# A change to a kernel

A Trainium2 kernel in raw Bass. Each change is traced through the code before it is run; then its result is given, and at the end why.

## The inputs

From the reference program:

~~~python
kernel_name = 'mk_recurrent_d1_jaxref_r8_3ca12a'
~~~

The reference program's inputs, by name, type and shape:

~~~text
L0_attn_x: float32 [8, 512, 128]
L0_attn_ln1_w: float32 [128]
L0_attn_ln1_b: float32 [128]
L0_attn_in_proj_w: float32 [644, 128]
L0_attn_conv_w: float32 [384, 4]
L0_attn_conv_b: float32 [384]
L0_attn_dt_bias: float32 [4]
L0_attn_A_log: float32 [4]
L0_attn_D: float32 [4]
L0_attn_norm_w: float32 [256]
L0_attn_out_proj_w: float32 [128, 256]
L0_attn_ln2_w: float32 [128]
L0_attn_ln2_b: float32 [128]
L0_attn_mlp_w1: float32 [512, 128]
L0_attn_mlp_b1: float32 [512]
L0_attn_mlp_w2: float32 [128, 512]
L0_attn_mlp_b2: float32 [128]
L0_ffn_n1_w: float32 [128]
L0_ffn_n2_w: float32 [128]
L0_ffn_wq: float32 [128, 128]
L0_ffn_wk: float32 [128, 128]
L0_ffn_wv: float32 [128, 128]
L0_ffn_wo: float32 [128, 128]
L0_ffn_qn_w: float32 [8]
L0_ffn_kn_w: float32 [8]
L0_ffn_gate_w: float32 [4, 128]
L0_ffn_e0_up: float32 [256, 128]
L0_ffn_e0_down: float32 [128, 256]
L0_ffn_e1_w1: float32 [256, 128]
L0_ffn_e1_w2: float32 [256, 128]
L0_ffn_e1_down: float32 [128, 256]
L0_ffn_e2_l1: float32 [256, 128]
L0_ffn_e2_l2: float32 [256, 256]
L0_ffn_e2_l3: float32 [256, 256]
L0_ffn_e2_l4: float32 [128, 256]
L0_ffn_e3_down: float32 [128, 128]
L0_ffn_e3_up: float32 [256, 128]
L0_ffn_e3_out: float32 [128, 256]
~~~

## The kernel

This version passes the check below. Parts that the changes do not touch are left out, as marked.

~~~python
from contextlib import ExitStack
import concourse.bass as bass
from concourse import mybir
F32 = mybir.dt.float32
F32R = mybir.dt.float32r
BF16 = mybir.dt.bfloat16
ALU = mybir.AluOpType
ACT = mybir.ActivationFunctionType
AX = mybir.AxisListType
P = 128
B, L, D = 8, 512, 128
T = L // P
NH, HP, NS = 4, 64, 64
DI = NH * HP
CONV = DI + 2 * NS
TAPS = 4
AH, HD = 16, 8
# ... lines 18 to 32 left out
DT_STEPS = 19
# ... lines 34 to 53 left out
def build(nc, x, weights, vectors, rows, consts, out):
    with ExitStack() as ctx:
        def sb(name, shape, dt=F32):
            return ctx.enter_context(nc.sbuf_tensor("sb_" + name, shape, dt))
# ... lines 58 to 60 left out
        def signal(name, per_round, ahead=0):
            sem = ctx.enter_context(nc.semaphore(name))
            per[sem.name], lead[sem.name] = per_round, ahead
            made.append(sem)
            return sem
        def at(sem, r, k):
            return (r + 2 + lead[sem.name]) * per[sem.name] + k
# ... lines 68 to 71 left out
        ident = cst[:, 0:P]
        upto = cst[:, P:2 * P]
        after = cst[:, 2 * P:3 * P]
        ones = cst[:, 3 * P:4 * P]
        future = cst[:, 4 * P:5 * P]
        before = cst[:, 5 * P:5 * P + 16].rearrange("p (e f) -> p e f", e=E)
        identb = sb("identb", [P, P], BF16)
        maskb = sb("maskb", [P, P], BF16)
# ... lines 80 to 82 left out
        neg_a = sb("neg_a", [P, NH])
# ... lines 84 to 93 left out
        xaT = sb("xaT", [P, L])
        xbT = sb("xbT", [P, L])
# ... lines 96 to 103 left out
        qT = sb("qT", [P, G, L], F32R)
        kT = sb("kT", [P, G, L], F32R)
# ... lines 106 to 108 left out
        mT = sb("mT", [16, 2, L], F32R)
        pr = sb("pr", [P, 4, 2, L])
        oT = sb("oT", [P, 2, L])
        rden = sb("rden", [P, T, 4])
        ao = sb("ao", [P, T, D])
        aoT = sb("aoT", [P, L])
        xc = sb("xc", [P, 3, L + 3])
        cv = sb("cv", [P, 3, L])
        cm = sb("cm", [P, L])
        xact = sb("xact", [P, 3, L])
        cT = sb("cT", [P, L])
        zraw = sb("zraw", [P, T, DI + NH])
        zs = zraw[:, :, 0:DI]
        sp = sb("sp", [P, 10, T, NH])
# ... lines 123 to 130 stand in the diff
        xw = sb("xw", [P, 2, DI])
        btok = sb("btok", [P, 2, NS])
        hst = sb("hst", [P, DI])
# ... lines 134 to 139 left out
        yT = sb("yT", [P, 2, L])
        x1 = sb("x1", [P, T, D])
        x1n = sb("x1n", [P, T, D])
        x1T = sb("x1T", [P, L])
# ... lines 144 to 150 left out
        xfT = sb("xfT", [P, L])
        gt = sb("gt", [P, 12, T, E])
        g1 = sb("g1", [P, 4, T])
        gq = sb("gq", [P, 2, T, E, E])
# ... lines 155 to 164 stand in the diff
        S_all = ps("S", [P, 4, L])
        S = [S_all[:, 2 * i:2 * i + 2, :] for i in range(2)]
        R = [ps(f"R{i}", [P, L]) for i in range(4)]
# ... lines 168 to 180 left out
        pool_set = signal("pool_set", 0)
        dve_set = signal("dve_set", 0)
        act_set = signal("act_set", 0)
        pool_passed = signal("pool_passed", 0)
# ... lines 185 to 198 left out
        up_ps = signal("up_ps", 19)
        qkT_ps = signal("qkT_ps", 2 * G)
        s_ps = signal("s_ps", G * UNITS)
        mT_ps = signal("mT_ps", G // 2)
# ... lines 203 to 208 stand in the diff
        hn_ps = signal("hn_ps", T - 1)
        yT_ps = signal("yT_ps", T)
        mlp_ps = signal("mlp_ps", 1)
# ... lines 212 to 230 left out
        mT_sb = signal("mT_sb", G // 2)
        act_up = signal("act_up", 17)
        conv_act = signal("conv_act", 1)
# ... lines 234 to 239 stand in the diff
        yss_sb = signal("yss_sb", T)
        yT_sb = signal("yT_sb", T)
        xaT_sb = signal("xaT_sb", 1, 1)
# ... lines 243 to 259 left out
        kT_sb = signal("kT_sb", G)
        conv_dve = signal("conv_dve", TAPS - 1)
        mx_sb = signal("mx_sb", G * UNITS)
# ... lines 263 to 268 stand in the diff
        xn_sb = signal("xn_sb", 1)
        xdt_sb = signal("xdt_sb", T)
        gm_sb = signal("gm_sb", T)
# ... lines 272 to 277 left out
        dve_sems = made[:]
        made.clear()
        x1b_sb = signal("x1b_sb", 1)
# ... lines 281 to 287 stand in the diff
        dt_sb = signal("dt_sb", DT_STEPS)
        pool_sems = made[:]
        block = ctx.enter_context(nc.Block())
# ... lines 291 to 297 left out
        def _(sp_e):
            for sem in (x_loaded, xres_loaded, c_moved, *m_moved, out_stored):
                sp_e.sem_inc(sem, per[sem.name])
# ... lines 301 to 306 left out
            sp_e.sem_inc(xres_loaded, 16)
            sp_e.sem_inc(out_stored, 16)
# ... lines 309 to 313 left out
            def rnd(r, tail, head, nxt):
# ... lines 315 to 318 left out
                if head:
# ... lines 320 to 323 left out
                    sp_e.sem_inc(sp_passed, 1)
# ... lines 325 to 327 left out
                    sp_e.sem_inc(sp_passed, 1)
# ... lines 329 to 349 left out
        def _(pe):
            def mm(o, lhsT, rhs, start=True, stop=True):
                return pe.matmul(o, lhsT, rhs, start=start, stop=stop, skip_group_check=True)
# ... lines 353 to 377 left out
            def max_scores(r, m):
                g, u = m // UNITS, m % UNITS
                if m == 3 * UNITS:
                    pe.wait_ge(dec_sb, at(dec_sb, r, 1))
# ... lines 382 to 404 left out
            def exp_scores(r, e):
# ... lines 406 to 412 left out
                for at_col, n in UNIT[u]:
                    for b in range(2):
                        j = 32 * heads_of(u)[b]
                        o = mm(S[pair_of_exp(e)][:, b, at_col:at_col + n], kT[j:j + 32, g, L - n:L - n + P],
                               qT[j:j + 32, g, L - n:L])
                o.then_inc(e_ps, 1)
            def exp_scores_of_four(r, e):
# ... lines 420 to 425 left out
                for at_col, n in UNIT[u]:
                    for j in range(4):
                        o = mm(bank(j)[:, at_col:at_col + n], kT[32 * j:32 * j + 32, g, L - n:L - n + P],
                               qT[32 * j:32 * j + 32, g, L - n:L])
                o.then_inc(e_ps, 2)
            def weigh_values(r, e):
# ... lines 432 to 439 left out
                for at_col, n in UNIT[u]:
                    i = T - n // P
                    for j in range(4):
                        o = mm(R[0][32 * j:32 * j + 32, i * P:L], va[:, i, 4 * g + j, :],
                               pr[:, (e + j // 2) % 4, j % 2, at_col:at_col + n], i == 0, i == T - 1)
                o.then_inc(pv_ps, 2)
            def turn_values(r, g):
                pe.wait_ge(oT_sb, at(oT_sb, r, g + 1))
                pe.wait_ge(yz_sb, at(yz_sb, r, g + 1))
                for t in range(T):
                    i = pe.transpose(R[3][:, t * P:(t + 1) * P], oT[:, g % 2, t * P:(t + 1) * P], ident)
                i.then_inc(ot_ps, 1)
            def cumulate(r):
                pe.wait_ge(dt_sb, at(dt_sb, r, DT_STEPS))
                pe.wait_ge(mx_sb, at(mx_sb, r, 3 * UNITS))
                flat = dta[:].rearrange("p c h -> p (c h)")
# ... lines 456 to 470 stand in the diff
                pe.wait_ge(c_moved, at(c_moved, r, 16))
                if c == 0:
# ... lines 473 to 475 left out
                for n in range(3):
                    pe.transpose(R[2][:, n * P:(n + 1) * P], xact[:, n, s], ident)
                mm(R[2][:, 3 * P:4 * P], xact[:, 2, s], cT[:, s]).then_inc(xt_ps, 1)
            def scan_outputs(r, c):
# ... lines 480 to 484 left out
                else:
                    pe.wait_ge(h_sb, at(h_sb, r, 2 * c - 1))
                    pe.wait_ge(ao_sb, at(ao_sb, r, 2 * c))
                    mm(R[3][:, DI:2 * DI], cT[:, s], hst[:], True, False)
                for n in range(2):
                    mm(R[3][:, n * P:(n + 1) * P], xact[:, n, s], diag_d[:, n, :], c == 0 and n == 0, False)
                for h in range(NH):
                    i = mm(R[3][:, h * HP:(h + 1) * HP], wm[:, c % 2, h, :],
                           xdt[:, c % 2, h * HP:(h + 1) * HP], False, True)
                i.then_inc(y_ps, 1)
            def new_state(r, c):
# ... lines 496 to 500 left out
                mm(R[1][0:NS, 0:DI], btok[:, c % 2, :], xw[:, c % 2, :]).then_inc(hn_ps, 1)
            def turn_y(r, c):
                pe.wait_ge(yz_sb, at(yz_sb, r, c + 1))
                pe.wait_ge(gm_sb, at(gm_sb, r, c + 1))
                for n in range(2):
                    i = pe.transpose(R[2][:, n * P:(n + 1) * P], yz[:, c % 2, n * P:(n + 1) * P], ident)
                i.then_inc(yT_ps, 1)
            def ring_free(r, k):
# ... lines 509 to 516 left out
                elif k - 4 <= 14:
                    pe.wait_ge(act_up, at(act_up, r, k - 3))
                elif k - 4 == 15:
                    pe.wait_ge(mT_sb, at(mT_sb, r, 1))
                elif k - 4 in (16, 17):
                    pe.wait_ge(act_up, at(act_up, r, k - 4))
# ... lines 523 to 526 left out
                else:
                    pe.wait_ge(act_up, at(act_up, r, 17))
            def up(r, k, name, n, src, ins=None):
                ring_free(r, k)
                if ins is not None:
                    pe.wait_ge(act_up, at(act_up, r, ins))
# ... lines 533 to 536 left out
                for kk, (a, b) in enumerate(zip(lhs, src)):
                    i = mm(R[k % 4][:, :], a, b, kk == 0, kk == len(src) - 1)
                i.then_inc(up_ps, 1)
            def experts_down(r, t, head):
                ring_free(r, 22 + t)
# ... lines 542 to 547 stand in the diff
                               w2(name, OC)[:, n, :], n == 0, n == 1)
                i.then_inc(moe_ps, 1)
            def project_x(r, n):
                pe.wait_ge(qkv_sb, at(qkv_sb, r, n + 1))
                mm(bank(n), w("x")[:, n * P:(n + 1) * P], xaT[:]).then_inc(xbc_ps, 1)
            def project_z(r, n):
# ... lines 554 to 558 left out
                mm(bank(t)[:, 0:DI + NH], xaT[:, t * P:(t + 1) * P], w("zdt")).then_inc(z_ps, 1)
            def dense(o, n):
                for _ in range(n):
                    mm(o, ident, cst[:, 0:256])
            def stage_b(r, tail, head):
# ... lines 564 to 566 left out
                if tail:
                    pe.wait_ge(yT_sb, at(yT_sb, r, 0))
                    for t in range(T):
                        for n in range(2):
                            i = mm(R[2][:, t * P:(t + 1) * P], yT[:, n, t * P:(t + 1) * P],
# ... lines 572 to 575 left out
                    for t in range(T):
                        i = pe.transpose(R[3][:, t * P:(t + 1) * P], oT[:, 1, t * P:(t + 1) * P], ident)
                    i.then_inc(ot3_ps, 1)
                if head:
                    pe.wait_ge(xbT_sb, at(xbT_sb, r, 0))
                    pe.wait_ge(p_sb, at(p_sb, r, 0))
                    for t in range(T):
                        mm(bank(t)[:, 0:3 * D], xbT[:, t * P:(t + 1) * P], w("qkv")).then_inc(qkv_ps, 1)
# ... lines 584 to 654 left out
                if tail:
                    up(r, 6, "e2b", 0, [h2a[:, 0], h2a[:, 1]], 3)
                    up(r, 7, "w1", 1, [x1T[:]])
                m_group(1, 0)
                if tail:
                    up(r, 8, "e2b", 1, [h2a[:, 0], h2a[:, 1]])
# ... lines 661 to 680 left out
                if tail:
# ... lines 682 to 684 left out
                    else:
                        pe.wait_ge(act_up, at(act_up, r, 12))
                    mm(R[19 % 4][:, :], w("e1b")[:, P:2 * P], xfT[:]).then_inc(up_ps, 1)
                if tail:
                    ring_free(r, 20)
                    pe.wait_ge(act_up, at(act_up, r, 14))
                    for t in range(T):
                        for n in range(4):
                            i = mm(R[0][:, t * P:(t + 1) * P], hm[:, n, t * P:(t + 1) * P],
                                   w("w2")[:, n * D:(n + 1) * D], n == 0, n == 3)
                    i.then_inc(mlp_ps, 1)
                if head:
                    cumulate(r)
# ... lines 698 to 703 stand in the diff
                if tail:
                    experts_down(r, 1, head)
                if head:
# ... lines 707 to 746 left out
                weigh_values(r, G * UNITS - 2)
            for sem in pe_sems:
                pe.sem_inc(sem, per[sem.name])
# ... lines 750 to 757 stand in the diff
            stage_b(-1, False, True)
            stage_a(-1)
            pe.wait_ge(wt_loaded, 16)
# ... lines 761 to 765 left out
        def _(act):
            def evac_qkv(r):
# ... lines 768 to 770 left out
                for t in range(T):
                    act.wait_ge(qkv_ps, at(qkv_ps, r, t + 1))
                    act.activation(qk[:, t].rearrange("p a h d -> p (a h d)"), bank(t)[:, 0:2 * D], ACT.Copy,
                                   scale=ratio[:, t:t + 1])
                    act.activation(va[:, t, :, 0:HD],
                                   bank(t)[:, 2 * D:3 * D].rearrange("p (h d) -> p h d", h=AH),
                                   ACT.Copy, scale=ratio[:, t:t + 1]).then_inc(qkv_sb, 1)
# ... lines 778 to 789 left out
            def evac_y(r, c):
                act.wait_ge(yT_ps, at(yT_ps, r, c + 1))
                act.wait_ge(op_ps, at(op_ps, r, 1))
                for n in range(2):
                    i = act.activation(yT[:, n, c * P:(c + 1) * P], R[2][:, n * P:(n + 1) * P], ACT.Copy,
                                       scale=vec[:, V_NORM + n:V_NORM + n + 1])
                i.then_inc(yT_sb, 1)
            def evac_a(r):
                act.wait_ge(xaT_ps, at(xaT_ps, r, 1))
                act.wait_ge(z_ps, at(z_ps, r, T))
                act.activation(xaT[:], R[1][:, :], ACT.Identity, bias=vec[:, V_LN1B:V_LN1B + 1],
                               scale=vec[:, V_LN1W:V_LN1W + 1]).then_inc(xaT_sb, 1)
            def evac_b(r):
                act.wait_ge(qkv_ps, at(qkv_ps, r, T))
                act.activation(xbT[:], R[1][:, :], ACT.Copy,
                               scale=vec[:, V_N1W:V_N1W + 1]).then_inc(xbT_sb, 1)
            def hidden(r, k, dst, func, bias=0.0):
                act.wait_ge(up_ps, at(up_ps, r, k + 1 if k < 15 else k))
                act.activation(dst, R[k % 4][:, :], func, bias=bias).then_inc(act_up, 1)
            def inverse_root(r, src, steps, sig, scale, which):
                act.activation(steps[:, 0, :], src, ACT.Ln, scale=scale,
                               bias=eps[:, which:which + 1]).then_inc(sig, 1)
                act.wait_ge(sig, at(sig, r, 1))
                act.activation(steps[:, 1, :], steps[:, 0, :], ACT.Exp, scale=-0.5).then_inc(sig, 1)
# ... lines 814 to 817 left out
            def evac_xc(r, n):
                act.wait_ge(xbc_ps, at(xbc_ps, r, n + 1))
                act.activation(xc[:, n, 3:L + 3], bank(n), ACT.Copy).then_inc(xc_sb, 1)
            def evac_z(r, n):
                t = (3, 0, 1, 2)[n]
                act.wait_ge(z_ps, at(z_ps, r, n + 1))
                act.activation(zraw[:, t, :], bank(t)[:, 0:DI + NH], ACT.Copy).then_inc(z_sb, 1)
            def stage_b(r, tail, head):
# ... lines 826 to 844 left out
                if head:
                    act.wait_ge(ssqk_sb, at(ssqk_sb, r, 1))
                    act.activation(rqk[:, 1], rqk[:, 0], ACT.Ln, scale=1.0 / HD,
                                   bias=eps[:, 1:2]).then_inc(rqk_sb, 1)
                    act.wait_ge(rqk_sb, at(rqk_sb, r, 1))
                    act.activation(rqk[:, 2], rqk[:, 1], ACT.Exp, scale=-0.5).then_inc(rqk_sb, 1)
# ... lines 851 to 866 left out
                if tail:
                    act.wait_ge(xfT_ps, at(xfT_ps, r, 1))
                    act.activation(xfT[:], R[0][:, :], ACT.Copy,
                                   scale=vec[:, V_N2W:V_N2W + 1]).then_inc(xfT_sb, 1)
                    act.wait_ge(x1T_ps, at(x1T_ps, r, 1))
                    act.activation(x1T[:], R[1][:, :], ACT.Identity, bias=vec[:, V_LN2B:V_LN2B + 1],
                                   scale=vec[:, V_LN2W:V_LN2W + 1]).then_inc(x1T_sb, 1)
                if head:
# ... lines 875 to 878 left out
                    for g in range(G):
                        act.wait_ge(qkT_ps, at(qkT_ps, r, 2 * g + 1))
                        act.activation(qT[:, g, :], bank(2 * g % 4), ACT.Copy).then_inc(qT_sb, 1)
                        if g == 1:
                            act.wait_ge(spa_sb, at(spa_sb, r, 3))
                            act.wait_ge(dt_sb, at(dt_sb, r, 0))
                            act.activation(sp[:, 2], sp[:, 1], ACT.Exp, scale=-1.0).then_inc(spe_sb, 1)
# ... lines 886 to 889 left out
                    act.activation(cv[:, 0], xc[:, 0, TAPS - 1:TAPS - 1 + L], ACT.Identity,
                                   bias=vec[:, V_CONVB:V_CONVB + 1],
                                   scale=vec[:, V_CONVW + TAPS - 1:V_CONVW + TAPS]).then_inc(conv_act, 1)
                elif tail:
                    gate_exp(r)
                if tail:
                    act.wait_ge(moe_ps, at(moe_ps, r, 0))
                    act.wait_ge(pv_ps, at(pv_ps, r, 0))
                    act.wait_ge(seg_ps, at(seg_ps, r, 0))
# ... lines 899 to 930 left out
            def exponentiate(r, e):
# ... lines 932 to 934 left out
                act.activation(pr[:, e % 4, :, 0:n], S[pair_of_exp(e)][:, :, 0:n], ACT.Exp).then_inc(p_sb, 1)
            def negative_exp(r):
                act.wait_ge(moe_sb, at(moe_sb, r, T * E))
                act.wait_ge(og_sb, at(og_sb, r, 0))
                act.activation(gs[:], x2[:], ACT.Exp, scale=-1.0).then_inc(gs_sb, 1)
# ... lines 940 to 946 left out
            def stage_a(r, tail):
                act.preload_act_table_set(EXP_LN)
                act.wait_ge(cum_ps, at(cum_ps, r, 1))
# ... lines 950 to 952 left out
                act.activation(dec[:].rearrange("p a c h -> p (a c h)"), S[0][:, 0, 0:48],
                               ACT.Exp).then_inc(dec_sb, 1)
# ... lines 955 to 960 stand in the diff
                        evac_values(r, g - 1)
                    if u == (2 if g == 0 else 1):
                        act.wait_ge(seg_ps, at(seg_ps, r, g + 1))
# ... lines 964 to 978 left out
            for sem in act_sems:
                act.sem_inc(sem, per[sem.name])
            for sem in (ry_sb, r2_sb, r3_sb, aoT_sb, x2ss_sb, xfT_sb, x1T_sb, gexp_sb, act_up, gs_sb):
# ... lines 982 to 987 stand in the diff
            evac_b(-2)
            stage_b(-1, False, True)
# ... lines 990 to 999 left out
        def _(dve):
# ... lines 1001 to 1003 left out
            def values(r, g, turned, done):
# ... lines 1005 to 1009 left out
                tt(ao[:, :, 32 * g:32 * g + 32].rearrange("p t (j d) -> p t j d", j=4),
                   view[:, :, :, 0:HD], rden[:].unsqueeze(3).broadcast_to([P, T, 4, HD]),
                   ALU.mult).then_inc(done, 1)
            def maxima(r, m):
                g, u = m // UNITS, m % UNITS
                heads = heads_of(u) if g < 3 else heads_of(u + 1)
                found = S[u % 2 if g < 3 else 0]
                dve.wait_ge(s_ps, at(s_ps, r, m + 1))
                for at_col, n in UNIT[u]:
                    o = dve.tensor_reduce(mx[:, n // P - 1, g, heads[0]:heads[1] + 1],
                                          found[:, :, at_col:at_col + n], AX.X, ALU.max, negate=True)
                o.then_inc(mx_sb, 1)
            def split_maxima(r, g):
# ... lines 1023 to 1026 left out
                tt(mhl[:, :, g, :, 1], mx[:, :, g, :], mhl[:, :, g, :, 0],
                   ALU.subtract).then_inc(mhl_sb, 1)
            def conv_tap(r, n, k):
# ... lines 1030 to 1033 left out
                stt(out=cv[:, n], in0=xc[:, n, k:k + L], scalar=vcol(V_CONVW + TAPS * n + k), in1=cv[:, n],
                    op0=ALU.mult, op1=ALU.add).then_inc(conv_dve, 1)
            def stats(r):
# ... lines 1037 to 1041 left out
                dve.sem_inc(dve_passed, 1)
# ... lines 1043 to 1052 left out
            def gate_logits(r):
# ... lines 1054 to 1066 left out
                dve.tensor_reduce(g1[:, 0, :], gt[:, 3], AX.X, ALU.max).then_inc(gate_sb, 1)
                yield
                dve.wait_ge(gate_sb, at(gate_sb, r, 5))
                tt(gt[:, 4], gt[:, 3], g1[:, 0, :].unsqueeze(2).broadcast_to([P, T, E]),
                   ALU.subtract).then_inc(gate_sb, 1)
                yield
            def gate_weights(r):
                prob = gt[:, 6]
                dve.wait_ge(gexp_sb, at(gexp_sb, r, 1))
                dve.tensor_reduce(g1[:, 1, :], gt[:, 5], AX.X, ALU.add).then_inc(wts_sb, 1)
# ... lines 1077 to 1096 left out
                tt(gq[:, 0], gq[:, 0], gq[:, 1], ALU.add).then_inc(wts_sb, 1)
                yield
                dve.wait_ge(wts_sb, at(wts_sb, r, 7))
                dve.tensor_reduce(gt[:, 7], gq[:, 0], AX.X, ALU.add).then_inc(wts_sb, 1)
# ... lines 1101 to 1106 left out
                dve.tensor_reduce(g1[:, 3, :], gt[:, 8], AX.X, ALU.add).then_inc(wts_sb, 1)
                yield
                dve.wait_ge(wts_sb, at(wts_sb, r, 10))
                ts(g1[:, 1, :], g1[:, 3, :], 1e-8, None, ALU.add).then_inc(wts_sb, 1)
# ... lines 1111 to 1118 left out
            def step_ratio(r):
                dve.wait_ge(spe_sb, at(spe_sb, r, 1))
                dve.wait_ge(dt_sb, at(dt_sb, r, 0))
                ts(sp[:, 3], sp[:, 2], 2.0, None, ALU.add).then_inc(rec_sb, 1)
                yield
                dve.wait_ge(rec_sb, at(rec_sb, r, 1))
                dve.reciprocal(sp[:, 4], sp[:, 3]).then_inc(rec_sb, 1)
                yield
            def stage_b(r, tail, head):
                if tail:
# ... lines 1129 to 1133 left out
                    for t in range(T):
                        stt(out=x1[:, t, :], in0=R[2][:, t * P:(t + 1) * P], scalar=ry[:, 1, t:t + 1],
                            in1=xn[:, t, :], op0=ALU.mult, op1=ALU.add).then_inc(x1_sb, 1)
                if tail:
# ... lines 1138 to 1142 left out
                    dve.sem_inc(dve_passed, 1)
# ... lines 1144 to 1146 left out
                if head:
                    dve.wait_ge(sq_sb, at(sq_sb, r, 1))
                    dve.tensor_reduce(rqk[:, 0], sq[:].rearrange("p t a h d -> p (t a h) d"), AX.X,
                                      ALU.add).then_inc(ssqk_sb, 1)
                if tail:
                    dve.wait_ge(wo_ps, at(wo_ps, r, 1))
                    tt(x2[:, :, MASKED:D], R[3][:, 0:T * OC].rearrange("p (t c) -> p t c", t=T),
                       xn[:, :, MASKED:D], ALU.add).then_inc(x2_sb, 1)
# ... lines 1155 to 1179 left out
                for a in range(2):
                    if head:
                        parts = tokqk[:, :, a, :, 0:2 * HD * (1 + a)]
                        dve.tensor_copy(
                            parts.rearrange("p t h (n d) -> p t h n d", d=HD)[:, :, :, ::1 + a].bitcast(F32R),
                            sq[:, :, a].unsqueeze(3).broadcast_to([P, T, AH, 2, HD])).then_inc(nqk_sb, 1)
                if head:
                    dve.wait_ge(nqk_sb, at(nqk_sb, r, 3))
                    tt(tokqk[:, :, 0, :, 2 * HD:3 * HD], sq[:, :, 0], tokqk[:, :, 0, :, 0:HD], ALU.subtract)
                    tt(tokqk[:, :, 1, :, HD:2 * HD], sq[:, :, 1], tokqk[:, :, 1, :, 0:HD],
                       ALU.subtract).then_inc(lo_sb, 1)
# ... lines 1191 to 1217 left out
                if tail:
                    for n in range(2):
                        dve.wait_ge(up_ps, at(up_ps, r, 18 + n))
                        dve.wait_ge(act_up, at(act_up, r, 16 + n))
                        dve.wait_ge(moe_ps, at(moe_ps, r, 0))
                        tt(h1[:, n], R[(18 + n) % 4][:, :], h1a[:, n], ALU.mult).then_inc(h1_sb, 1)
                    dve.wait_ge(mlp_ps, at(mlp_ps, r, 1))
# ... lines 1225 to 1230 stand in the diff
                        for e in range(E):
                            if e:
                                dve.wait_ge(moe_sb, at(moe_sb, r, E * t + e))
                            else:
                                dve.wait_ge(wts_sb, at(wts_sb, r, 13))
                            stt(out=x2[:, t, MASKED:D], in0=R[(22 + t) % 4][:, e * OC:(e + 1) * OC],
                                scalar=wts[:, t, e:e + 1], in1=x2[:, t, MASKED:D],
# ... lines 1238 to 1243 stand in the diff
                    ts(gs[:], gs[:], 1.0, None, ALU.add).then_inc(gr_sb, 1)
                else:
                    dve.wait_ge(gr_sb, at(gr_sb, r, 1))
                    dve.reciprocal(gs[:, step - 1, :], gs[:, step - 1, :]).then_inc(gr_sb, 1)
            def join(r, step):
# ... lines 1249 to 1255 left out
                else:
                    dve.wait_ge(og_sb, at(og_sb, r, 2))
                    dve.wait_ge(xres_loaded, at(xres_loaded, r, 16))
                    tt(xres[:], gs[:], xres[:], ALU.add).then_inc(og_sb, 1)
            def scan_products(r, c):
                dve.wait_ge(xt_ps, at(xt_ps, r, c + 1))
                dve.wait_ge(dt_sb, at(dt_sb, r, DT_STEPS))
# ... lines 1263 to 1265 left out
                tt(xdt[:, c % 2, :].rearrange("p (h d) -> p h d", h=NH),
                   R[2][:, 0:DI].rearrange("p (h d) -> p h d", h=NH),
                   dt[:, c, :].unsqueeze(2).broadcast_to([P, NH, HP]), ALU.mult).then_inc(xdt_sb, 1)
                dve.tensor_copy(btok[:, c % 2, :], R[2][:, DI:DI + NS])
                tt(gm[:, c % 2, :], R[2][:, 3 * P:4 * P], upto, ALU.mult).then_inc(gm_sb, 1)
            def scan_weights(r, c):
# ... lines 1272 to 1274 left out
                tt(wm[:, c % 2], es[:, c % 2], gm[:, c % 2, :].unsqueeze(1).broadcast_to([P, NH, P]),
                   ALU.mult).then_inc(wm_sb, 1)
            def scan_combine(r, c):
# ... lines 1278 to 1283 left out
                else:
                    tt(yc[:, 0, :].rearrange("p (h d) -> p h d", h=NH),
# ... lines 1286 to 1289 left out
                    tt(yc[:, 1, :], R[3][:, 0:DI], yc[:, 0, :], ALU.add).then_inc(yc_sb, 1)
# ... lines 1291 to 1293 left out
            def scan_state(r, c):
# ... lines 1295 to 1297 left out
                else:
                    tt(hdec[:].rearrange("p (h d) -> p h d", h=NH),
                       hst[0:NS, :].rearrange("p (h d) -> p h d", h=NH),
                       dec[0:NS, 2, c, :].unsqueeze(2).broadcast_to([NS, NH, HP]),
                       ALU.mult).then_inc(h_sb, 1)
                    dve.wait_ge(h_sb, at(h_sb, r, 2 * c))
                    tt(hst[0:NS, :], R[1][0:NS, 0:DI], hdec[:], ALU.add).then_inc(h_sb, 1)
            def stage_a(r, tail):
                dve.wait_ge(rn_sb, at(rn_sb, r, 0))
                for e in range(G * UNITS):
# ... lines 1308 to 1322 left out
                    for t in XN_AT.get(e, ()):
                        i = ts(xn[:, t, :], xin[:, t, :], mv[:, t, 0:1], lnv[:, 1, t:t + 1],
                               ALU.subtract, ALU.mult)
# ... lines 1326 to 1336 left out
            for sem in dve_sems:
                dve.sem_inc(sem, per[sem.name])
            for sem in (ao3_sb, x1_sb, ln2_sb, x2_sb, xf_sb, x1n_sb, gate_sb, wts_sb, h1_sb, sv_sb, moe_sb, gr_sb, og_sb):
                dve.sem_inc(sem, per[sem.name])
            stats(-2)
# ... lines 1342 to 1350 stand in the diff
                ts(diag_d[:, n, :], ident, vcol(V_DCH + n), None, ALU.mult).then_inc(dve_set, 1)
# ... lines 1352 to 1358 stand in the diff
                stage_b(r, True, True)
                stage_a(r, True)
# ... lines 1361 to 1363 left out
            for t in range(T):
# ... lines 1365 to 1367 left out
                tt(xres[:, t, :], gs[:, t, :], xres[:, t, :], ALU.add).then_inc(last_join, 1)
        @block.gpsimd
        def _(pool):
            tt, ts = pool.tensor_tensor, pool.tensor_scalar
            def first_norms(r, step):
                var = mv[:, :, 1]
                if step == 0:
# ... lines 1375 to 1377 left out
                    pool.sem_inc(pool_passed, 1)
                    ts(lnv[:, 0, :], var, 1.0, EPS, ALU.mult, ALU.add).then_inc(rn_sb, 1)
                    pool.wait_ge(rn_sb, at(rn_sb, r, 1))
                    tt(lnv[:, 1, :], lnv[:, 0, :], minus_half[:, 0:T], ALU.pow).then_inc(rn_sb, 1)
                elif step == 1:
# ... lines 1383 to 1387 left out
                    pool.sem_inc(pool_passed, 1)
                    ts(lnv[:, 4, :], lnv[:, 3, :], 1.0, EPS, ALU.mult, ALU.add).then_inc(rn_sb, 1)
                    ts(lnv[:, 5, :], lnv[:, 3, :], 1.0, EPS_RMS, ALU.mult, ALU.add).then_inc(rn_sb, 1)
                else:
# ... lines 1392 to 1396 left out
                    pool.sem_inc(pool_passed, 1)
# ... lines 1398 to 1402 left out
            def stage_b(r, tail, head):
                if head:
# ... lines 1405 to 1409 left out
                    pool.sem_inc(pool_passed, 1)
                    pool.wait_ge(z_sb, at(z_sb, r, T))
                    pool.sem_inc(pool_passed, 1)
                    pool.wait_ge(dt_sb, at(dt_sb, r, 0))
                    tt(sp[:, 0], zraw[:, :, DI:DI + NH],
                       row[:, R_DTB:R_DTB + NH].unsqueeze(1).broadcast_to([P, T, NH]),
                       ALU.add).then_inc(spa_sb, 1)
                    pool.wait_ge(spa_sb, at(spa_sb, r, 1))
                    pool.sem_inc(pool_passed, 1)
                    ts(sp[:, 1], sp[:, 0], 0.0, 2.0, ALU.max, ALU.mult).then_inc(spa_sb, 1)
                    pool.wait_ge(spa_sb, at(spa_sb, r, 2))
                    tt(sp[:, 1], sp[:, 1], sp[:, 0], ALU.subtract).then_inc(spa_sb, 1)
                if tail:
                    pool.wait_ge(x1n_sb, at(x1n_sb, r, 1))
                    pool.sem_inc(pool_passed, 1)
                    tt(x1[:], x1[:], row[:, R_B2:R_B2 + D].unsqueeze(1).broadcast_to([P, T, D]),
                       ALU.add).then_inc(x1b_sb, 1)
                if head:
                    pool.wait_ge(xc_sb, at(xc_sb, r, 3))
                    pool.sem_inc(pool_passed, 1)
                    pool.wait_ge(conv_sb, at(conv_sb, r, 0))
                    pool.sem_inc(pool_passed, 1)
                    for n in (1, 2):
                        base = at(conv_pool, r, (n - 1) * (2 * TAPS - 1))
                        ts(cv[:, n], xc[:, n, 3:3 + L], vec[:, V_CONVW + 4 * n + 3:V_CONVW + 4 * n + 4],
                           vec[:, V_CONVB + n:V_CONVB + n + 1], ALU.mult, ALU.add).then_inc(conv_pool, 1)
                        for i, k in enumerate((2, 1, 0)):
                            tap = V_CONVW + 4 * n + k
                            if i or n == 2:
                                pool.wait_ge(conv_pool, base + (2 * i + 1 if i else 0))
                                pool.sem_inc(pool_passed, 1)
                            ts(cm[:], xc[:, n, k:k + L], vec[:, tap:tap + 1], 0.0, ALU.mult,
                               ALU.add).then_inc(conv_pool, 1)
                            pool.wait_ge(conv_pool, base + 2 * i + 2)
                            tt(cv[:, n], cv[:, n], cm[:], ALU.add).then_inc(conv_pool, 1)
                    time_steps(r)
            def time_steps(r):
                pool.wait_ge(rec_sb, at(rec_sb, r, 2))
                tt(sp[:, 5], sp[:, 2], sp[:, 4], ALU.mult).then_inc(dt_sb, 1)
                pool.wait_ge(dt_sb, at(dt_sb, r, 1))
                tt(sp[:, 6], sp[:, 5], sp[:, 5], ALU.mult).then_inc(dt_sb, 1)
                pool.wait_ge(dt_sb, at(dt_sb, r, 2))
                pool.sem_inc(pool_passed, 1)
                ts(sp[:, 7], sp[:, 6], 1.0 / 15, 1.0 / 13, ALU.mult, ALU.add).then_inc(dt_sb, 1)
                for n, c in enumerate((11, 9, 7, 5, 3)):
                    pool.wait_ge(dt_sb, at(dt_sb, r, 3 + 2 * n))
                    tt(sp[:, 3], sp[:, 7], sp[:, 6], ALU.mult).then_inc(dt_sb, 1)
                    pool.wait_ge(dt_sb, at(dt_sb, r, 4 + 2 * n))
                    pool.sem_inc(pool_passed, 1)
                    ts(sp[:, 7], sp[:, 3], 1.0, 1.0 / c, ALU.mult, ALU.add).then_inc(dt_sb, 1)
                pool.wait_ge(dt_sb, at(dt_sb, r, 13))
                tt(sp[:, 3], sp[:, 7], sp[:, 6], ALU.mult).then_inc(dt_sb, 1)
                pool.wait_ge(dt_sb, at(dt_sb, r, 14))
                pool.sem_inc(pool_passed, 1)
                ts(sp[:, 7], sp[:, 3], 2.0, 2.0, ALU.mult, ALU.add).then_inc(dt_sb, 1)
                ts(sp[:, 9], sp[:, 0], 0.0, 0.0, ALU.max, ALU.add).then_inc(dt_sb, 1)
                pool.wait_ge(dt_sb, at(dt_sb, r, 15))
                tt(sp[:, 8], sp[:, 7], sp[:, 5], ALU.mult).then_inc(dt_sb, 1)
                pool.wait_ge(dt_sb, at(dt_sb, r, 17))
                pool.sem_inc(pool_passed, 1)
                pool.wait_ge(xdt_sb, at(xdt_sb, r, 0))
                tt(dt[:], sp[:, 8], sp[:, 9], ALU.add).then_inc(dt_sb, 1)
# ... lines 1472 to 1490 stand in the diff
                    pool.sem_inc(pool_passed, 1)
                    keep = pr[:, e % 4, :, 0:cols_of(u)]
# ... lines 1493 to 1501 left out
                    if u == 2 and g < T - 1:
                        pool.wait_ge(xdt_sb, at(xdt_sb, r, g + 1))
                        pool.wait_ge(dec_sb, at(dec_sb, r, 1))
                        pool.wait_ge(hn_ps, at(hn_ps, r, g - 1 if g >= 2 else 0))
                        tt(xw[:, g % 2, :].rearrange("p (h d) -> p h d", h=NH),
# ... lines 1507 to 1514 stand in the diff
                pool.sem_inc(sem, per[sem.name])
            for sem in (x1b_sb,):
                pool.sem_inc(sem, per[sem.name])
            pool.memset(minus_half[:], -0.5).then_inc(pool_set, 1)
            pool.memset(eps[:, 0:1], EPS).then_inc(pool_set, 1)
            pool.memset(eps[:, 1:2], EPS_RMS).then_inc(pool_set, 1)
# ... lines 1521 to 1526 stand in the diff
                first_norms(-2, step)
            pool.wait_ge(pool_set, 5)
            pool.memset(va[:, :, :, HD:HD + 1], 1.0).then_inc(pool_set, 1)
# ... lines 1530 to 1536 stand in the diff
            with pool.Fori(0, B - 1) as r:
                stage_b(r, True, True)
# ... lines 1539 to 1580 left out
    at = np.arange(P)
# ... lines 1582 to 1594 left out
~~~

## The check

Each version is built for the chip and then run in the instruction-level simulator with its race detector on. The run must end, and the outputs must be finite and agree with the reference within bounds. A version can fail by a data race, a semaphore race, a deadlock, NaN or inf, wrong values, a read of memory that it has not written, or a refusal by the build. The simulator fills memory that was never written with NaN and refuses most reads of bytes that still belong to an earlier tile.

## Change 1, to the kernel above

~~~diff
--- before.py
+++ after.py
@@ -123,8 +123,15 @@
         dt = sb("dt", [P, T, NH])
         dta = sb("dta", [P, T, NH])
         dec = sb("dec", [P, 3, T, NH])
-        rs = sb("rs", [P, 2, NH, P])
         es = sb("es", [P, 2, NH, P])
+        cs = sb("cs", [P, T, 32])
+        seg_v = sb("seg_v", [P, P])
+        seg_l = sb("seg_l", [P, T, P], F32R)
+        seg_r = sb("seg_r", [P, NH, P], F32R)
+        seg_low = sb("seg_low", [P, T])
+        seg_high = sb("seg_high", [P, T])
+        seg_sums = sb("seg_sums", [P, 2])
+        seg_head = sb("seg_head", [P, NH])
         gm = sb("gm", [P, 2, P])
         wm = sb("wm", [P, 2, NH, P])
         xdt = sb("xdt", [P, 2, DI])
@@ -155,10 +162,10 @@
         wts = sb("wts", [P, T, E])
         share = pr[:].rearrange("p a h l -> p (a h) l")
         hm, h0, h2c = share[:, 0:4], share[:, 4:6], share[:, 6:8]
-        h2a = rs[:].rearrange("p k h t -> p k (h t)")
         h2b = es[:].rearrange("p k h t -> p k (h t)")
         h1a = wm[:].rearrange("p k h t -> p k (h t)")
         h1 = sb("h1", [P, 2, L])
+        h2a = sb("h2a", [P, 2, L])
         h3a = sb("h3a", [P, L])
         h3b = sb("h3b", [P, 2, L])
         gs = sb("gs", [P, T, D])
@@ -203,6 +210,7 @@
         e_ps = signal("e_ps", G * UNITS)
         pv_ps = signal("pv_ps", G * UNITS)
         cum_ps = signal("cum_ps", 1)
+        csT_ps = signal("csT_ps", 1)
         seg_ps = signal("seg_ps", T)
         xt_ps = signal("xt_ps", T)
         y_ps = signal("y_ps", T)
@@ -234,6 +242,7 @@
         conv_sb = signal("conv_sb", 1)
         zs_sb = signal("zs_sb", 1)
         dec_sb = signal("dec_sb", 1)
+        segl_sb = signal("segl_sb", 1 + T)
         seg_sb = signal("seg_sb", T)
         p_sb = signal("p_sb", G * UNITS)
         oT_sb = signal("oT_sb", G)
@@ -263,6 +272,7 @@
         mhl_sb = signal("mhl_sb", 2 * G)
         h1_sb = signal("h1_sb", 2)
         sv_sb = signal("sv_sb", 1)
+        cs_sb = signal("cs_sb", 2)
         moe_sb = signal("moe_sb", T * E)
         gr_sb = signal("gr_sb", 1 + T)
         og_sb = signal("og_sb", 3)
@@ -281,7 +291,7 @@
         qw_sb = signal("qw_sb", 1)
         conv_pool = signal("conv_pool", 2 * (2 * TAPS - 1))
         spa_sb = signal("spa_sb", 3)
-        rs_sb = signal("rs_sb", T)
+        segr_sb = signal("segr_sb", 1)
         pm_sb = signal("pm_sb", G * UNITS)
         xw_sb = signal("xw_sb", T - 1)
         rn_sb = signal("rn_sb", 10, 1)
@@ -456,15 +466,22 @@
                 for n, lhs in enumerate((upto, after, ones)):
                     i = mm(S[0][:, 0, 16 * n:16 * n + 16], lhs, flat)
                 i.then_inc(cum_ps, 1)
+            def turn_sums(r):
+                pe.wait_ge(cs_sb, at(cs_sb, r, 2))
+                pe.wait_ge(act_up, at(act_up, r, 17))
+                pe.transpose(R[1][:, 0:P], cs[:].rearrange("p c k -> p (c k)"), ident).then_inc(csT_ps, 1)
             def segments(r, c):
-                pe.wait_ge(rs_sb, at(rs_sb, r, c + 1))
+                pe.wait_ge(segl_sb, at(segl_sb, r, 1 + T))
+                pe.wait_ge(segr_sb, at(segr_sb, r, 1))
                 if c == 0:
                     pe.wait_ge(moe_sb, at(moe_sb, r, 4 * E))
                 elif c == 1:
                     pe.wait_ge(h_sb, at(h_sb, r, 1))
                 else:
                     pe.wait_ge(h_sb, at(h_sb, r, 2 * c - 1))
-                mm(R[1][:, :], after, rs[:, c % 2].rearrange("p h t -> p (h t)")).then_inc(seg_ps, 1)
+                mm(R[1][:, :], seg_l[:, c, :], seg_r[:].rearrange("p h t -> p (h t)"), True, False)
+                mm(R[1][:, :].rearrange("p (h t) -> p h t", h=NH), maskb[:],
+                   identb[:].unsqueeze(1).broadcast_to([P, NH, P]), False, True).then_inc(seg_ps, 1)
             def scan_inputs(r, c):
                 s = slice(c * P, (c + 1) * P)
                 pe.wait_ge(conv_sb, at(conv_sb, r, 1))
@@ -542,6 +559,8 @@
                 if t == 0:
                     pe.wait_ge(act_up, at(act_up, r, 17))
                     pe.wait_ge(h1_sb, at(h1_sb, r, 2))
+                if t == 3 and head:
+                    pe.wait_ge(segl_sb, at(segl_sb, r, 1 + T))
                 for e, (h, name) in enumerate(((h0, "e0d"), (h1, "e1d"), (h2c, "e2d"), (h3b, "e3d"))):
                     for n in range(2):
                         i = mm(R[(22 + t) % 4][:, e * OC:(e + 1) * OC], h[:, n, t * P:(t + 1) * P],
@@ -698,6 +717,7 @@
                 if tail:
                     experts_down(r, 0, head)
                 if head:
+                    turn_sums(r)
                     exp_scores(r, 0)
                     max_scores(r, MAX_AT[0])
                     mask_scores(r, MAX_AT[0])
@@ -750,8 +770,8 @@
             for sem in (op_ps, ot3_ps, aoT_ps, wo_ps, xfT_ps, x1T_ps, gate_ps, up_ps, mlp_ps, moe_ps):
                 pe.sem_inc(sem, per[sem.name])
             pe.wait_ge(c_loaded, 48)
-            pe.wait_ge(pool_set, 10)
-            pe.wait_ge(dve_set, 7)
+            pe.wait_ge(pool_set, 11)
+            pe.wait_ge(dve_set, 13)
             pe.wait_ge(xab_sb, at(xab_sb, -2, 1))
             transposes(R[1], lambda t: xa[:, t, :]).then_inc(xaT_ps, 1)
             pe.wait_ge(wh_loaded, 16)
@@ -955,6 +975,15 @@
                 for e in range(G * UNITS):
                     g, u = e // UNITS, e % UNITS
                     exponentiate(r, e)
+                    if e == 0:
+                        act.wait_ge(csT_ps, at(csT_ps, r, 1))
+                        act.wait_ge(segr_sb, at(segr_sb, r, 0))
+                        act.activation(seg_v[:], R[1][:, 0:P], ACT.Identity, bias=seg_sums[:, 1:2],
+                                       scale=seg_sums[:, 0:1]).then_inc(segl_sb, 1)
+                        act.wait_ge(seg_ps, at(seg_ps, r, 0))
+                        for c in range(T):
+                            act.activation(seg_l[:, c, :], R[1][:, 0:P], ACT.Identity, bias=seg_low[:, c:c + 1],
+                                           scale=seg_high[:, c:c + 1]).then_inc(segl_sb, 1)
                     if u == 0 and g > 0:
                         evac_y(r, g - 1)
                     if u == 1 and g > 0:
@@ -982,6 +1011,7 @@
                 act.sem_inc(sem, per[sem.name])
             act.wait_ge(c_loaded, 48)
             act.wait_ge(pool_set, 3)
+            act.wait_ge(dve_set, 6)
             act.preload_act_table_set(EXP_LN)
             act.activation(neg_a[:], row[:, R_ALOG:R_ALOG + NH], ACT.Exp).then_inc(act_set, 1)
             evac_a(-2)
@@ -1225,6 +1255,8 @@
                     dve.wait_ge(x1b_sb, at(x1b_sb, r, 1))
                     tt(x1[:], R[0][:, :].rearrange("p (t c) -> p t c", t=T), x1[:],
                        ALU.add).then_inc(sv_sb, 1)
+                if head:
+                    sums_in_parts(r)
                 for t in range(T):
                     if tail:
                         dve.wait_ge(moe_ps, at(moe_ps, r, t + 1))
@@ -1238,6 +1270,15 @@
                                 op0=ALU.mult, op1=ALU.add).then_inc(moe_sb, 1)
                     if head and t < 2:
                         maxima(r, MAX_AT[t])
+            def sums_in_parts(r):
+                total = S[0][:, 0, 0:T * NH].rearrange("p (c h) -> p c h", h=NH).unsqueeze(2)\
+                    .broadcast_to([P, T, 2, NH])
+                parts = cs[:, :, 0:16].rearrange("p c (x y h) -> p c x y h", x=2, y=2)
+                dve.wait_ge(cum_ps, at(cum_ps, r, 1))
+                dve.wait_ge(csT_ps, at(csT_ps, r, 0))
+                dve.tensor_copy(parts[:, :, :, 0].bitcast(F32R), total).then_inc(cs_sb, 1)
+                dve.wait_ge(cs_sb, at(cs_sb, r, 1))
+                tt(parts[:, :, :, 1], total, parts[:, :, :, 0], ALU.subtract).then_inc(cs_sb, 1)
             def sigmoid(r, step):
                 if step == 0:
                     dve.wait_ge(gs_sb, at(gs_sb, r, 1))
@@ -1342,9 +1383,20 @@
             dve.wait_ge(c_loaded, 48)
             dve.tensor_copy(identb[:], ident).then_inc(dve_set, 1)
             dve.tensor_copy(maskb[:], future).then_inc(dve_set, 1)
+            by_part = ident.rearrange("p (c k) -> p c k", c=T)
+            dve.tensor_reduce(seg_low[:], by_part[:, :, 0:8], AX.X, ALU.add).then_inc(dve_set, 1)
+            dve.tensor_reduce(seg_high[:], by_part[:, :, 8:16], AX.X, ALU.add, negate=True).then_inc(dve_set, 1)
+            dve.wait_ge(dve_set, 4)
+            dve.tensor_reduce(seg_sums[:, 0:1], seg_low[:], AX.X, ALU.add).then_inc(dve_set, 1)
+            dve.tensor_reduce(seg_sums[:, 1:2], seg_high[:], AX.X, ALU.add, negate=True).then_inc(dve_set, 1)
+            dve.tensor_reduce(sp[:, 0], by_part[:, :, 0:16].rearrange("p c (m h) -> p c h m", h=NH),
+                              AX.X, ALU.add).then_inc(dve_set, 1)
+            dve.wait_ge(dve_set, 7)
+            dve.tensor_reduce(seg_head[:], sp[:, 0].rearrange("p c h -> p h c"), AX.X,
+                              ALU.add).then_inc(dve_set, 1)
             ts(wqk[:], row[:, R_QN:R_QN + HD].unsqueeze(1).broadcast_to([P, AH, HD]), HD ** -0.5, None,
                ALU.mult).then_inc(dve_set, 1)
-            dve.wait_ge(dve_set, 3)
+            dve.wait_ge(dve_set, 9)
             tt(wqk[:], wqk[:], row[:, R_KN:R_KN + HD].unsqueeze(1).broadcast_to([P, AH, HD]),
                ALU.mult).then_inc(dve_set, 1)
             for n in range(2):
@@ -1352,7 +1404,7 @@
             dve.wait_ge(act_set, 1)
             ts(neg_a[:], neg_a[:], -1.0, None, ALU.mult).then_inc(dve_set, 1)
             norms(-2)
-            dve.wait_ge(dve_set, 7)
+            dve.wait_ge(dve_set, 13)
             stage_b(-1, False, True)
             stage_a(-1, False)
             with dve.Fori(0, B - 1) as r:
@@ -1472,19 +1524,14 @@
                 pool.wait_ge(dt_sb, at(dt_sb, r, 18))
                 pool.sem_inc(pool_passed, 1)
                 pool.wait_ge(cum_ps, at(cum_ps, r, 0))
-                pool.sem_inc(pool_passed, 1)
-                pool.wait_ge(rs_sb, at(rs_sb, r, 0))
                 tt(dta[:], dt[:], neg_a[:].unsqueeze(1).broadcast_to([P, T, NH]),
                    ALU.mult).then_inc(dt_sb, 1)
-            def decays(r, c, tail):
-                pool.wait_ge(dt_sb, at(dt_sb, r, DT_STEPS))
-                if c == 0 and tail:
-                    pool.wait_ge(up_ps, at(up_ps, r, 9))
-                pool.wait_ge(seg_ps, at(seg_ps, r, c - 1))
-                tt(rs[:, c % 2], upto.unsqueeze(1).broadcast_to([P, NH, P]),
-                   dta[:, c, :].unsqueeze(2).broadcast_to([P, NH, P]), ALU.mult).then_inc(rs_sb, 1)
             def stage_a(r, tail):
-                decays(r, 0, tail)
+                pool.wait_ge(segl_sb, at(segl_sb, r, 1))
+                pool.sem_inc(pool_passed, 1)
+                pool.wait_ge(seg_ps, at(seg_ps, r, 0))
+                tt(seg_r[:], seg_v[:].unsqueeze(1).broadcast_to([P, NH, P]),
+                   seg_head[:].unsqueeze(2).broadcast_to([P, NH, P]), ALU.mult).then_inc(segr_sb, 1)
                 for e in range(G * UNITS):
                     g, u = e // UNITS, e % UNITS
                     pool.wait_ge(p_sb, at(p_sb, r, e + 1))
@@ -1507,8 +1554,6 @@
                            xdt[:, g % 2, :].rearrange("p (h d) -> p h d", h=NH),
                            dec[:, 1, g, :].unsqueeze(2).broadcast_to([P, NH, HP]),
                            ALU.mult).then_inc(xw_sb, 1)
-                    if u == 3 and g < T - 1:
-                        decays(r, g + 1, tail)
                     if e in NORM_AT:
                         first_norms(r, NORM_AT.index(e))
             for sem in pool_sems:
@@ -1521,6 +1566,7 @@
             pool.memset(va[:], 0.0).then_inc(pool_set, 1)
             pool.memset(tokqk[:], 0.0).then_inc(pool_set, 1)
             pool.memset(xc[:, :, 0:3], 0.0).then_inc(pool_set, 1)
+            pool.memset(cs[:], 0.0).then_inc(pool_set, 1)
             pool.memset(cT[:], 0.0).then_inc(pool_set, 1)
             pool.memset(hst[:], 0.0).then_inc(pool_set, 1)
             for step in range(3):
@@ -1530,7 +1576,7 @@
             pool.memset(tokqk[:, :, 1, :, 3 * HD:3 * HD + 2], 1.0).then_inc(pool_set, 1)
             pool.wait_ge(c_loaded, 48)
             pool.sem_inc(pool_passed, 1)
-            pool.wait_ge(dve_set, 7)
+            pool.wait_ge(dve_set, 13)
             pool.sem_inc(pool_passed, 1)
             stage_b(-1, False, True)
             stage_a(-1, False)
~~~

### Trace

1. The hunks in order.
   - Buffers: `rs` goes. `cs`, `seg_v`, `seg_l`, `seg_r` (both F32R), four small constants and a separate `h2a` come.
   - Semaphores: `csT_ps` 1, `segl_sb` 5, `cs_sb` 2 and `segr_sb` 1 are added; `rs_sb` goes.
   - PE: `turn_sums` transposes `cs` into R[1]; `segments` becomes an F32R product plus a bf16 mask; `experts_down` waits at t=3; set-up counts become 11 and 13.
   - ACT: `seg_v` and four `seg_l` slices at e==0, plus a `dve_set` 6 wait.
   - DVE: `sums_in_parts` and six set-up reductions.
   - Pool: `decays` goes, `seg_r` comes, and `cs` is zeroed.

2. Is the algebra the same? `cumulate` with n=0 uses `upto`, so S[0] columns 0..15 hold the inclusive sum for (c,h). In `cs`, each 32-column block c has k=0..3 high part, 4..7 remainder, 8..11 high, 12..15 remainder, and zeros from 16. After the transpose, partition 32c+k holds that row over tokens.
   - `seg_low` is 1 where k<8. `seg_high` is -1 where 8<=k<16, through `negate=True`. `seg_sums` is (1,0) for k<8, (0,1) for 8..15, (0,0) beyond.
   - So `seg_v` is sum_t, then 1, then 0. `seg_l[:, c, i]` is 1, then -sum_i, and 0 outside block c.
   - `seg_head` is 1 where k%4==h and k<16. The product is sum_t - sum_i for head h, each from a high and a low part.
   The old value was the sum over i<k<=t, which is the same for t>=i.

3. What of t<i, where the difference is positive and its Exp could overflow? The second matmul adds `maskb[t, i]`. `future` is named for key after query, so i>t receives the mask. Its contents and the body of `mask_scores` are left out. With that reading, Exp yields 0 there, and `gm` is multiplied by `upto` anyway. The first matmul has start True and the second False, both over the whole of R[1], so accumulation is correct under the Trainium skill's PSUM page: only the first clears the bits, and the next adds where they are set.

4. Set-up counts. `dve_set`: identb 1, maskb 2, low 3, high 4, sums 5 and 6, sp 7, head 8, wqk 9 and 10, diag 11 and 12, neg_a 13. The waits 4, 7, 9, 13 and ACT's 6 each cover their operands. `pool_set` rises from 10 to 11; the `cs` memset is seventh, so Pool's wait for 5 still covers `va` and `tokqk`. `sp[:, 0]` is scratch here, and Pool rewrites it only after `dve_set` 13. Every `cs` byte is written before the transpose, because PE waits for `pool_set` 11. No NaN is multiplied by a zero scale.

5. Round r=-1, values. The new semaphores sit inside the `made` groups of their own engines, so each gets its `per` at start. `at(segl_sb,-1,0)` is 5 and the full count 10; `at(csT_ps,-1,0)` is 1 and then 2; `cs_sb` goes 2 to 4. `act_up` 17 gives 34, and two initial increments of 17 supply it, so `turn_sums` passes without a tail.

6. Does `turn_sums` overwrite a live R[1]? Ring slot 17 is R[1], and `act_up` 17 means ACT has evacuated it. Expert t=0..3 use R[2], R[3], R[0], R[1]. Only t=3 hits R[1], and there PE waits for `segl_sb` 1+T, after all five ACT reads. `segments` waits for the same count, which covers r=-1, and c=0 also waits for `moe_sb` 4E. Later c wait for `h_sb`. R[1] is ordered.

7. Does the t=3 wait close a cycle? ACT gives `segl_sb` after `exponentiate(r, 0)`, which needs `e_ps` from `exp_scores(r, 0)`. PE issues that straight after `turn_sums` and before expert 1. `negative_exp`, which needs all of `moe_sb`, is printed apart from the e==0 block. The head of `exponentiate` and the three lines before `dec` are left out; nothing printed needs a moe count there. Overwriting `hm` in `pr` at e=0 needs only the earlier mlp matmuls, which precede `exp_scores(r, 0)` on PE. The PE page has matmuls finishing in program order.
   DVE reaches `sums_in_parts` after `mlp_ps`, and PE issues `cumulate` right after mlp without needing any later DVE step printed. Pool blocks on `segl_sb` 1 before its first masking, and ACT's e=0 does not need that masking. No cycle.

8. Reuse across rounds. `cs` waits for the old `csT_ps`. `seg_v` waits for the old `segr_sb`. `seg_l` and `seg_r` wait for the old `seg_ps` count, which is the full T. Pool reads `seg_v` after `segl_sb` 1. Within DVE, the remainder waits for `cs_sb` 1. All are closed.

9. Removed waits. `decays` waited for `dt_sb`, for `up_ps` 9 (the `h2a` alias) and for `seg_ps`. `dta` is now read only by `cumulate`, and its rewrite keeps `cum_ps` at k=0. The alias is gone, so `up_ps` 9 guards nothing.

10. S[0] bank 0. DVE reads columns 0..15 after `cum_ps`; ACT reads 0..47 for `dec` after the same `cum_ps`. Nothing printed orders these two reads. The PSUM page says that even a ScalarE read with a VectorE read in one bank and quadrant collides on silicon. Under the check's wording, a bank conflict is listed beside accesses that nothing orders; two reads alter no bytes, so whether the detector reports them is open. Writers are ordered: PE passes `cs_sb` 2 before the next scores, and score group 3 also waits for `dec_sb`.

11. Legality. Pool touches only SBUF. DVE's subtract has one PSUM input. Free dims are at most three (c, x, h). F32R operands are written as F32R by ACT and Pool. The transpose is fp32 with an fp32 identity.
   Space: 4096 B leave; 512+512+2048+2048+16+16+8+16+4096 = 9272 B come, a net 5176 B per partition. The total cannot be formed.

12. Forecast: the arithmetic, counts, reuse and R[1] ordering close. The riskiest new access is the csT block in R[1], closed by the t=3 wait on `segl_sb`. What remains is the unordered pair of reads of S[0] (possible, not certain) and the unseen space total. A pass is the likelier result.

Verdict before the run: it passes the check (chance of passing: 73 in 100).

### Result

The version failed with a data race.

~~~text
PsumBankConflict: PSUM bank conflict (core 0): Activation READ(S) and the earlier DVE READ(S) both use PSUM bank 0, partitions 0-31, and nothing orders them: the earlier instruction is DVE instruction #71 and engine Activation is only synchronized with DVE instructions through #68.
Prior Instruction I-2770 : DVE TensorCopy wait:S[csT_ps]>=1 out=[dt.float32r@sb_cs_set:[[128, 128], [32, 4], [8, 2], [1, 4]]] in=[dt.float32@S_set:[[2048, 128], [4, 4], [0, 2], [1, 4]]]  update:S[cs_sb]++1
Current Instruction I-1907 : ACT Activation wait:S[xw_sb]>=3 out=[dt.float32@sb_dec_set:[[48, 128], [1, 48]]] in=[dt.float32@S_set:[[2048, 128], [1, 48]], 0, 1, 0] func=ActivationFunctionType.Exp  update:S[dec_sb]++1
~~~

## Trying a fix

Step 10 found it: I-2770, the `TensorCopy` of `sums_in_parts`, and I-1907, the `dec` activation, are that unordered pair in round -1. Activation knows DVE only through #68, not #71. It needs `cs_sb` at 2, which covers the `subtract` too.

~~~diff
--- before.py
+++ after.py
@@ -968,4 +968,5 @@
                 act.preload_act_table_set(EXP_LN)
                 act.wait_ge(cum_ps, at(cum_ps, r, 1))
+                act.wait_ge(cs_sb, at(cs_sb, r, 2))
                 act.wait_ge(h_sb, at(h_sb, r, 0))
                 act.wait_ge(yc_sb, at(yc_sb, r, 0))
~~~

Both DVE reads of S[0] now complete before ACT reads it for `dec`. `sums_in_parts` needs `cum_ps` and last round's `csT_ps`, and nothing printed ahead of it needs this round's `dec_sb`, so no cycle appears. The next round's `cs_sb` increments follow a new `cumulate`, which PE reaches after its `dec_sb` wait. No count or buffer changes. A second fault in the new R[1] traffic or in left-out lines remains the main risk. Chance of passing: 76 in 100.

The patched version passed the check.

The run confirms that the wait for `cs_sb` at 2 removes the conflict and brings no deadlock; the patched version was not run on a chip. The patch cures the fault: `dec` reads the bank only after both DVE reads have completed. It keeps the whole change. It gives up any overlap of `dec` with `sums_in_parts`: ACT now waits there until DVE has finished `sums_in_parts`.

## Why change 1 failed

The deciding rule is on the Trainium skill's PSUM page: two engines that access one bank and quadrant must be ordered, reads against reads included. A shared wait on `cum_ps` releases both readers and orders neither. Before the change, `dec` was the only printed reader of the sums that `cumulate` leaves, so `cum_ps` alone was enough.

A chip is exposed as well: the page measured ScalarE-read with VectorE-read raising `PSUM_COLLISION`, with colliding readers mostly getting wrong data.

The trace in hindsight. Step 10 found the exact pair and cited the right rule, then discounted it: "two reads alter no bytes, so whether the detector reports them is open". That was an assumption. The step also misreported the check, whose wording lists a data race and names no bank conflict. The page's statement that read against read collides was reason enough to count the pair as a fault: `S_all` is `[P, 4, L]` in fp32, so `S[0][:, 0, :]` is one 2 KiB bank.

Step 12 then ranked the pair as "possible, not certain", though no printed wait orders it. The patched version keeps the other hunks as they were and passes, so the space total that steps 11 and 12 left open was no obstacle.

To carry over. When a change adds an access to a PSUM bank that another engine also accesses in the same quadrant, check that waits, direct or through other engines, order one access after the other's completion. A shared wait on the producing matmul does not order its two readers, and read against read counts as a conflict.
